# A change to a kernel

A Trainium2 kernel in raw Bass. Each change is traced through the code before it is run; then its result is given, and at the end why.

## The inputs

From the reference program:

~~~python
kernel_name = 'mk_conv_preact_d2_conv_nchw128_3c73a5'
~~~

The reference program's inputs, by name, type and shape:

~~~text
x: float32 [8, 128, 256, 256]
L0_conv_theta_s: float32 [128, 2]
L0_conv_w_dw: float32 [128]
L0_conv_w_pw: float32 [128, 128]
L1_conv_w_c1: float32 [128, 512]
L1_conv_b_c1: float32 [128]
L1_conv_bn1_g: float32 [128]
L1_conv_bn1_b: float32 [128]
L1_conv_dw_w: float32 [128, 1, 3, 3]
L1_conv_dw_b: float32 [128]
L1_conv_gn_g: float32 [128]
L1_conv_gn_b: float32 [128]
L1_conv_pw1_w: float32 [128, 128]
L1_conv_pw1_b: float32 [128]
L1_conv_pw2_w: float32 [128, 128]
L1_conv_pw2_b: float32 [128]
L1_conv_w_c2: float32 [512, 128]
L1_conv_b_c2: float32 [512]
L1_conv_bn2_g: float32 [512]
L1_conv_bn2_b: float32 [512]
~~~

## The kernel

This version passes the check below. Parts that the changes do not touch are left out, as marked.

~~~python
from contextlib import ExitStack
import concourse.bass as bass
from concourse import mybir
F32 = mybir.dt.float32
BF16 = mybir.dt.bfloat16
ALU = mybir.AluOpType
ACT = mybir.ActivationFunctionType
P = 128
B, H, W = 8, 256, 256
HH, HW = H // 2, W // 2
G = 4
BANK = 512
ROWS = 8
CH = ROWS * W
NCH = H // ROWS
SLOTS = 4
NG = NCH // SLOTS
HC = CH // 4
# ... lines 19 to 26 stand in the diff
assert HC == BANK and NCH % SLOTS == 0 and TILE == 2 * BANK
def preact_kernel(nc, x, theta_s, w_dw, w_pwT, w_c1T, b_c1, bn1_g, bn1_b, dw_w, dw_b, gn_g, gn_b,
                  pw1_wT, pw1_b, pw2_wT, pw2_b, w_c2T, b_c2, bn2_g, bn2_b, out):
    x1_dram = nc.dram_tensor("x1_dram", (B * NCH, P, CH), F32, kind="Internal").ap()
    y1_dram = nc.dram_tensor("y1_dram", (B * NT, P, TILE), F32, kind="Internal").ap()
    h2_dram = nc.dram_tensor("h2_dram", (B * NT, P, TILE), F32, kind="Internal").ap()
    with ExitStack() as ctx:
        def sb(name, shape, dt=F32):
            return ctx.enter_context(nc.sbuf_tensor(name, shape, dt))
        def sem(name):
            return ctx.enter_context(nc.semaphore(name))
        ident = sb("ident", [P, P])
        group_mean = sb("group_mean", [P, P])
        all_mean = sb("all_mean", [P, P])
# ... lines 41 to 48 left out
        taps = sb("taps", [P, 9])
        tap_diag = sb("tap_diag", [P, len(PE_TAPS), P])
        bdw = sb("bdw", [P, 1])
        gn = sb("gn", [P, 2])
        pw1T = sb("pw1T", [P, P])
        bpw1 = sb("bpw1", [P, 1])
        pw2T = sb("pw2T", [P, P])
        bpw2 = sb("bpw2", [P, 1])
        c2T = sb("c2T", [P, 4, P])
# ... lines 58 to 68 left out
        scale0, scale0r, q0, bias0 = (small[:, k:k + 1] for k in range(8, 12))
        pad_u = small[:, 12:13]
        q1, bias1, h_scale, h_bias = (small[:, k:k + 1] for k in range(13, 17))
        ln_scale, ln_shift, bias_pw1, h2_mean = (small[:, k:k + 1] for k in range(17, 21))
# ... lines 73 to 78 left out
        w_pw1b = sb("w_pw1b", [P, P])
        stats_x = sb("stats_x", [P, NCH * 4 * 6])
        sums_x1 = sb("sums_x1", [P, 2, NCH])
        stats_y1 = sb("stats_y1", [P, B * NCH * 6])
        stats_o = sb("stats_o", [P, NT * 2 * 6])
        gram = sb("gram", [P, P + 1])
# ... lines 85 to 87 left out
        def cut(n):
            at[0] += n
            assert at[0] <= 38500
            return arena[:, at[0] - n:at[0]]
        ring = cut((SLOTS * ROWS + 2) * W).rearrange("p (r c) -> p r c", c=W)
# ... lines 93 to 98 stand in the diff
        h_pad = cut((HH + 2) * (HW + 2)).rearrange("p (r c) -> p r c", c=HW + 2)
        o_all = cut(HH * HW).rearrange("p (r c) -> p r c", c=HW)
        y1_in = o_in = [cut(TILE) for _ in range(2)]
        a_buf = [cut(BANK) for _ in range(2)]
        h2_buf = [cut(BANK) for _ in range(2)]
        hT_buf = [cut(4 * (P + 1)).rearrange("p (k c) -> p k c", k=4) for _ in range(2)]
        at[0] = (SLOTS * ROWS + 2) * W
        h2_in = [cut(TILE) for _ in range(2)]
        g_buf = [cut(4 * HC).rearrange("p (q n) -> p q n", q=4) for _ in range(2)]
# ... lines 108 to 119 stand in the diff
        vec_ready, vec_done = sem("vec_ready"), sem("vec_done")
        shift_ready, c1_ready = sem("shift_ready"), sem("c1_ready")
# ... lines 122 to 134 stand in the diff
        hT_done, hT_ready = sem("hT_done"), sem("hT_ready")
        gram_done, gram_added = sem("gram_done"), sem("gram_added")
        c2_done, g_ready, s_done = sem("c2_done"), sem("g_ready"), sem("s_done")
        x1_stored = [sem(f"x1_stored{k}") for k in range(2)]
        y1_stored = [sem(f"y1_stored{k}") for k in range(2)]
        h2_stored = [sem(f"h2_stored{k}") for k in range(2)]
        out_stored = [sem(f"out_stored{s}") for s in range(SLOTS)]
        def nth(t, back=0):
            return t + (1 + LEAD - back)
        CONSTS = 7
        PARAMS = [(theta[:, :], theta_s), (wdw[:, :], w_dw), (pwT[:, :], w_pwT), (c1T[:, :, :], w_c1T),
                  (bc1[:, :], b_c1), (bn1[:, 0:1], bn1_g), (bn1[:, 1:2], bn1_b), (taps[:, :], dw_w),
                  (bdw[:, :], dw_b), (gn[:, 0:1], gn_g), (gn[:, 1:2], gn_b), (pw1T[:, :], pw1_wT),
                  (bpw1[:, :], pw1_b), (pw2T[:, :], pw2_wT), (bpw2[:, :], pw2_b), (c2T[:, :, :], w_c2T),
                  (bc2[:, :], b_c2), (bn2[:, 0, :], bn2_g), (bn2[:, 1, :], bn2_b)]
        def wait_alone(eng, value, *sems):
            for s_ in sems:
                eng.wait_ge(s_, value)
            eng.sem_inc(passed, 1)
        block = ctx.enter_context(nc.Block())
        @block.sync
# ... lines 156 to 202 stand in the diff
            def load_output_group(g):
                for s in range(SLOTS):
                    if s % 2 == 0:
                        sp.wait_ge(c2_done, nth(g * SLOTS + s, SLOTS - 1))
                        sp.dma_start(h2_in[s // 2], h2_dram[g * 2 + s // 2]).then_inc(h2_loaded[s // 2], 16)
                    if not isinstance(g, int):
                        sp.wait_ge(out_stored[s], g * 16)
# ... lines 210 to 217 left out
        def _(pool):
# ... lines 219 to 231 left out
            with pool.Fori(0, B) as b:
                with pool.Fori(0, NG) as g:
                    for s in range(SLOTS):
                        pool.wait_ge(out_ready, b * NCH + g * SLOTS + (s + 1))
                        pool.dma_start(out[b, :, bass.ds((g * SLOTS + s) * CH, CH)]
                                       .rearrange("p (r c) -> p r c", c=W), slot(s)).then_inc(out_stored[s], 16)
        @block.scalar
# ... lines 239 to 257 stand in the diff
                    k = s // 2
                    act.wait_ge(c1_done, nth(t))
                    if s % 2 == 0:
                        act.wait_ge(y1_stored[k], b * (16 * NG) + g * 16 + 16)
                        act.wait_ge(y1_counted, nth(t, SLOTS - 1))
                    nc.scalar.activation(y1_out[k][:, (s % 2) * HC:(s % 2 + 1) * HC], ps[:, s, :],
                                         ACT.Identity, bias=bias1).then_inc(y1_ready, 1)
                    if s % 2 == 1:
                        act.wait_ge(y1_ready, nth(t))
# ... lines 267 to 301 stand in the diff
            with act.Fori(0, B * NCH // 2) as i:
                for k in range(2):
                    act.wait_ge(c2_done, nth(i * 2 + k))
                    act.wait_ge(s_done, nth(i * 2 + k, 2))
                    for q in range(4):
                        last = nc.scalar.activation(g_buf[k][:, q, :], ps[:, 4 * k + q, :], ACT.Gelu,
                                                    bias=z_bias[:, q:q + 1], scale=z_scale[:, q:q + 1])
                    last.then_inc(g_ready, 1)
        @block.tensor
        def _(pe):
            mm = nc.tensor.matmul
            for counter in (conv_done, c1_done, dw_done, pw1_done, pw2_done, hT_done, gram_done, c2_done):
                pe.sem_inc(counter, LEAD)
            def channel_means(n, weights):
                pe.wait_ge(mom_ready, n)
                mm(ps_small[:, 0:2], weights[:, :], mom, start=True, stop=True).then_inc(gmom_ready, 1)
            def vector_product(n, weights, vec):
                pe.wait_ge(vec_ready, n)
                mm(ps_small[:, 4:5], weights, vec, start=True, stop=True).then_inc(vec_done, 1)
            def shift_group(b, g):
                for s in range(SLOTS):
# ... lines 323 to 399 stand in the diff
            mm(ps[:, 1, 0:P], h2_mean_row[:, 0, :], h2_mean_row[:, 1, :], start=True, stop=True).then_inc(cov_done, 1)
            pe.wait_ge(cov_ready, 3)
            mm(ps[:, 2, :], gram[:, 0:P], c2T[:, :, :], start=True, stop=True)
            for q in range(4):
                last = mm(ps[:, 3, q:q + 1], c2T[:, q, :], h2_mean, start=True, stop=True)
            last.then_inc(cov_done, 1)
            pe.wait_ge(cov_ready, 4)
            for q in range(4):
                last = mm(ps[:, 4, q:q + 1], cov_w[:, q, :], ones[:, 0:1], start=True, stop=True)
            last.then_inc(cov_done, 1)
            pe.wait_ge(bn2_ready, 1)
            with pe.Fori(0, B * NG) as g:
                for s in range(SLOTS):
# ... lines 413 to 415 left out
                    pe.wait_ge(g_ready, nth(g * SLOTS + s, 2))
                    for q in range(4):
                        last = mm(ps[:, 4 * k + q, :], c2T[:, q, :], h2_in[s // 2][:, k * HC:(k + 1) * HC],
                                  start=True, stop=True)
                    last.then_inc(c2_done, 1)
# ... lines 421 to 427 stand in the diff
                steps[0], steps[1] = base, 0
            def done(ins):
                steps[1] += 1
# ... lines 431 to 472 left out
            tt(c1H[:, 1, :], cov_w[:, 0, :], cov_w[:, 2, :], ALU.subtract)
            tt(c1H[:, 2, :], cov_w[:, 1, :], cov_w[:, 3, :], ALU.add)
            done(tt(c1H[:, 3, :], cov_w[:, 1, :], cov_w[:, 3, :], ALU.subtract))
            done(ts(c1H[:, :, :], c1H[:, :, :], 0.5, None, ALU.mult))
            for n, (dy, dx) in enumerate(PE_TAPS):
                ts(tap_diag[:, n, :], ident[:, :], taps[:, 3 * dy + dx:3 * dy + dx + 1], None, ALU.mult)
            nc.vector.memset(gram[:, :], 0.0).then_inc(setup_done, 1)
# ... lines 480 to 498 stand in the diff
                    op0=ALU.mult, op1=ALU.add).then_inc(u_up, 1)
# ... lines 500 to 532 stand in the diff
                    op0=ALU.mult, op1=ALU.add).then_inc(mom_ready, 1)
                normaliser(b * 2 + 1, b * 2 + 1)
                done(tt(scale0, center_w, rstd, ALU.mult))
                done(tt(scale0r, scale0, right, ALU.mult))
                done(tt(q0, wdw[:, :], rstd, ALU.mult))
                tt(q0, q0, gmom[:, 0:1], ALU.mult).then_inc(vec_ready, 1)
                ts(w_center[:, :], pwT[:, :], scale0, None, ALU.mult)
                ts(w_right[:, :], pwT[:, :], scale0r, None, ALU.mult)
                done(tt(pad_u, gmom[:, 0:1], inv_center_y, ALU.mult))
                for k in range(2):
                    for col in (0, W + 1):
                        ts(u_buf[k][:, :, col], ones[:, 0:ROWS], pad_u, None, ALU.mult)
                done(pad_row(0))
# ... lines 546 to 559 stand in the diff
                ts(mom, mom, 1.0 / (H * W), None, ALU.mult).then_inc(mom_ready, 1)
                normaliser(b * 2 + 2, b * 2 + 2)
                tt(q1, rstd, gmom[:, 0:1], ALU.mult).then_inc(vec_ready, 1)
                done(ts(w_c1b[:, :, :], c1H[:, :, :], rstd, None, ALU.mult))
                dve.wait_ge(vec_done, b * 2 + 2)
                stt(out=bias1, in0=ps_small[:, 4:5], scalar=-2.0, in1=bc1[:, :],
                    op0=ALU.mult, op1=ALU.add).then_inc(c1_ready, 1)
                with dve.Fori(0, NG) as g:
                    for s in range(SLOTS):
                        t = b * NCH + g * SLOTS + s
                        dve.wait_ge(y1_ready, nth(t))
# ... lines 571 to 576 stand in the diff
            done(nc.vector.bn_aggr(mom, stats_y1[:, :]))
            done(ts(tmp, mom[:, 1:2], 1.0, None, ALU.mult))
            root(2 * B + 1)
            done(tt(h_scale, bn1[:, 0:1], rstd, ALU.mult))
            done(tt(tmp, mom[:, 0:1], h_scale, ALU.mult))
            tt(h_bias, bn1[:, 1:2], tmp, ALU.subtract)
            for k in range(2):
                dve.wait_ge(y1_stored[k], 16 * (B * NT // 2) + 16)
            for edge in (0, HH + 1):
                nc.vector.memset(h_pad[:, edge, :], 0.0)
            for edge in (0, HW + 1):
                nc.vector.memset(h_pad[:, 1:HH + 1, edge], 0.0)
            for k in range(2):
                last = nc.vector.memset(hT_buf[k][:, :, P], 1.0)
# ... lines 591 to 626 stand in the diff
                stt(out=mom[:, 1:2], in0=mom[:, 0:1], scalar=mom[:, 0:1], in1=mom[:, 1:2],
                    op0=ALU.mult, op1=ALU.add).then_inc(mom_ready, 1)
                normaliser(b + (2 * B + 1), b + (2 * B + 2))
                done(tt(ln_scale, rstd, gn[:, 0:1], ALU.mult))
                done(stt(out=ln_shift, in0=bdw[:, :], scalar=gmom[:, 0:1], in1=ln_scale,
                         op0=ALU.subtract, op1=ALU.mult))
                tt(ln_shift, ln_shift, gn[:, 1:2], ALU.add).then_inc(vec_ready, 1)
# ... lines 634 to 652 stand in the diff
            dve.wait_ge(gram_added, nth(B * NT, 1))
            ts(h2_mean, gram[:, P:P + 1], 1.0 / count, None, ALU.mult).then_inc(cov_ready, 1)
            dve.wait_ge(cov_done, 1)
            ts(h2_mean_row[:, 0, :], ps[0:1, 0, 0:P], -1.0, None, ALU.mult)
            nc.vector.tensor_copy(h2_mean_row[:, 1, :], ps[0:1, 0, 0:P]).then_inc(cov_ready, 1)
            dve.wait_ge(cov_done, 2)
            stt(out=gram[:, 0:P], in0=gram[:, 0:P], scalar=1.0 / count, in1=ps[:, 1, 0:P],
                op0=ALU.mult, op1=ALU.add).then_inc(cov_ready, 1)
# ... lines 661 to 674 left out
            with dve.Fori(0, B * NG) as g:
                for s in range(SLOTS):
# ... lines 677 to 684 left out
                    cells = slot(s).rearrange("p (r a) c -> p a r c", a=2)
# ... lines 686 to 691 left out
                    for a in range(2):
# ... lines 693 to 695 left out
                        for e in range(2):
                            last = stt(out=pixels[:, e], in0=band, scalar=0.5 - e, in1=pixels[:, e],
# ... lines 698 to 740 left out
~~~

## The check

Each version is built for the chip and then run in the instruction-level simulator with its race detector on. The run must end, and the outputs must be finite and agree with the reference within bounds. A version can fail by a data race, a semaphore race, a deadlock, NaN or inf, wrong values, a read of memory that it has not written, or a refusal by the build. The simulator fills memory that was never written with NaN and refuses most reads of bytes that still belong to an earlier tile. The race detector takes semaphore waits and drains, with what follows from them, as order. Queue order serves between TensorE's matmuls and transposes, except in the row-tile case below; on another engine it does not order a compute instruction's write after an earlier compute instruction's read, whatever the distance. It also counts as data races, when nothing orders them, two engines on one PSUM bank and 32-partition quadrant, reads included; two matmuls from different row tiles of one tiling mode into one bank and quadrant; and two Pool instructions in which different Q7 cores both read or both write the same 16 partitions, the cores being counted from each operand's start partition. A wait on an engine's compute instruction covers its earlier compute instructions. Most reads of SBUF or PSUM bytes last written under another tensor's name are refused, padding included.

## Change 1, to the kernel above

~~~diff
--- before.py
+++ after.py
@@ -19,8 +19,10 @@
 TROWS = 8
 TILE = TROWS * HW
 NT = HH // TROWS
-PE_TAPS = [(0, 0), (0, 1), (0, 2), (1, 0)]
-DVE_TAPS = [(1, 1), (1, 2), (2, 0), (2, 1), (2, 2)]
+PE_TAPS = [(0, 0), (0, 1), (0, 2)]
+DVE_TAPS = [(1, 0), (1, 1), (1, 2), (2, 0), (2, 1), (2, 2)]
+ADDS = len(DVE_TAPS) - 1
+DW_LAG = 2
 EPS = 1e-5
 TINY = 2.0 ** -30
 LEAD = 4
@@ -93,6 +95,7 @@
         u_buf = [cut(ROWS * (W + 2)).rearrange("p (r c) -> p r c", c=W + 2) for _ in range(2)]
         v_buf = [cut(CH) for _ in range(2)]
         x1_buf = [cut(CH) for _ in range(2)]
+        ahead = [cut(CH) for _ in range(SLOTS)]
         squares = cut(CH // 2).bitcast(BF16)
         y1_out = [cut(TILE) for _ in range(2)]
         at[0] = 0
@@ -108,12 +111,15 @@
         s_buf = [cut(4 * HC).rearrange("p (q n) -> p q n", q=4) for _ in range(2)]
         ps = ctx.enter_context(nc.psum_tensor("ps", [P, 8, BANK], F32))
         ps_small = ps[:, 7, :]
+        def banks(k):
+            return ps[:, 4 * k:4 * k + 4, :].rearrange("p a n -> p (a n)")
         def slot(s, above=0, below=0):
             return ring[:, 1 + s * ROWS - above:1 + (s + 1) * ROWS + below, :]
         params_in = sem("params_in")
         passed = sem("passed")
         consts_made = sem("consts_made")
         setup_done = sem("setup_done")
+        primed = sem("primed")
         dve_step = sem("dve_step")
         mom_ready, gmom_ready = sem("mom_ready"), sem("gmom_ready")
         var_ready, std_ready = sem("var_ready"), sem("std_ready")
@@ -122,13 +128,15 @@
         bn1_ready, ln_ready, bn2_ready = sem("bn1_ready"), sem("ln_ready"), sem("bn2_ready")
         cov_ready, cov_done = sem("cov_ready"), sem("cov_done")
         slot_in = [sem(f"slot_in{s}") for s in range(SLOTS)]
-        u_up, u_done, v_done = sem("u_up"), sem("u_done"), sem("v_done")
+        ahead_in = [sem(f"ahead_in{s}") for s in range(SLOTS)]
+        u_up, v_done = sem("u_up"), sem("v_done")
         dw_acc, dw_counted = sem("dw_acc"), sem("dw_counted")
         halves_done, out_ready = sem("halves_done"), sem("out_ready")
         y1_loaded = [sem(f"y1_loaded{k}") for k in range(2)]
         h2_loaded = [sem(f"h2_loaded{k}") for k in range(2)]
         xe_loaded = [sem(f"xe_loaded{s}") for s in range(SLOTS)]
-        x_counted, conv_done, x1_ready, sq_done = sem("x_counted"), sem("conv_done"), sem("x1_ready"), sem("sq_done")
+        x_counted, x_in_psum, u_done = sem("x_counted"), sem("x_in_psum"), sem("u_done")
+        conv_done, x1_ready, sq_done = sem("conv_done"), sem("x1_ready"), sem("sq_done")
         c1_done, y1_ready, y1_counted = sem("c1_done"), sem("y1_ready"), sem("y1_counted")
         h_ready, dw_done, dw_taken = sem("h_ready"), sem("dw_done"), sem("dw_taken")
         pw1_done, a_ready, pw2_done, h2_ready = sem("pw1_done"), sem("a_ready"), sem("pw2_done"), sem("h2_ready")
@@ -156,47 +164,64 @@
         def _(sp):
             for dst, src in PARAMS:
                 sp.dma_start(dst, src).then_inc(params_in, 16)
-            def load_x(b, g, s, above=0, below=0):
+            def load_x_ahead(b, g, s):
+                sp.wait_ge(x_counted, nth(b * NCH + g * SLOTS + s, SLOTS))
+                sp.dma_start(ahead[s], x[b, :, bass.ds((g * SLOTS + s) * CH, CH)]).then_inc(ahead_in[s], 16)
+            def load_ring(b, g, s, first=False, last=False):
+                t = b * NCH + g * SLOTS + s
+                above, below = int(s == 0 and not first), int(s == SLOTS - 1 and not last)
+                wait_alone(sp, nth(t, SLOTS), x_in_psum)
+                sp.wait_ge(u_done, nth(t, SLOTS if s == SLOTS - 1 else SLOTS - 1))
                 sp.dma_start(slot(s, above, below),
                              x[b, :, bass.ds(((g * SLOTS + s) * ROWS - above) * W, (ROWS + above + below) * W)]
                              .rearrange("p (r c) -> p r c", c=W)).then_inc(slot_in[s], 16)
-            def load_shift_group(b, g, first=False, last=False):
-                for s in range(SLOTS):
-                    if first:
-                        sp.wait_ge(x_counted, nth(b * NCH + (NCH - SLOTS + s)))
-                    else:
-                        sp.wait_ge(x1_ready, nth(b * NCH + g * SLOTS + s, SLOTS))
-                    load_x(b, g, s, int(s == 0 and not first), int(s == SLOTS - 1 and not last))
-            with sp.Fori(0, B) as b:
-                wait_alone(sp, nth(b * NCH, 1), c1_done)
+            def load_group(b, g, following, first=False, last=False):
+                for s in range(SLOTS):
+                    load_ring(b, g, s, first, last)
+                    if following and not first:
+                        load_x_ahead(b + 1, g, s)
+                if following and first:
+                    sp.wait_ge(c1_done, nth(b * NCH, 1))
+                    for s in range(SLOTS):
+                        load_x_ahead(b + 1, g, s)
+            def load_image(b, following):
+                load_group(b, 0, following, first=True)
+                with sp.Fori(1, NG - 1) as g:
+                    load_group(b, g, following)
+                load_group(b, NG - 1, following, last=True)
+                wait_alone(sp, nth((b + 1 + int(following)) * NCH, 1), x_counted)
                 with sp.Fori(0, NG) as g:
                     for s in range(SLOTS):
-                        sp.wait_ge(x_counted, nth(b * NCH + g * SLOTS + s, SLOTS))
-                        load_x(b, g, s)
-                load_shift_group(b, 0, first=True)
-                with sp.Fori(1, NG - 1) as g:
-                    load_shift_group(b, g)
-                load_shift_group(b, NG - 1, last=True)
-                sp.wait_ge(x1_ready, nth(b * NCH, 1 - NCH))
-                wait_alone(sp, b * (16 * NCH // 2) + (16 * NCH // 2 + 16), *x1_stored)
-                with sp.Fori(0, NG) as g:
-                    for s in range(SLOTS):
-                        sp.wait_ge(c1_done, nth(b * NCH + g * SLOTS + s, SLOTS))
-                        sp.dma_start(slot(s), x1_dram[b * NCH + g * SLOTS + s]
-                                     .rearrange("p (r c) -> p r c", c=W)).then_inc(slot_in[s], 16)
+                        wait_alone(sp, nth(b * NCH + g * SLOTS + s, SLOTS), c1_done)
+                        sp.wait_ge(x1_stored[s % 2], b * (8 * NCH) + g * (8 * SLOTS) + (s // 2 * 16 + 32))
+                        sp.dma_start(ahead[s], x1_dram[b * NCH + g * SLOTS + s]).then_inc(ahead_in[s], 16)
+            with sp.Fori(0, NG) as g:
+                for s in range(SLOTS):
+                    load_x_ahead(0, g, s)
+            with sp.Fori(0, B - 1) as b:
+                load_image(b, following=True)
+            load_image(B - 1, following=False)
             for k in range(2):
                 sp.wait_ge(y1_stored[k], 16 * (B * NT // 2) + 16)
             sp.wait_ge(bn1_ready, 1)
-            with sp.Fori(0, B) as b:
+            def planes_step(b, i, new, old):
+                for k in range(2):
+                    j = i * 2 + k
+                    if new:
+                        sp.wait_ge(h_ready, nth(b * NT + j, 2))
+                        sp.dma_start(y1_in[k], y1_dram[b * NT + j]).then_inc(y1_loaded[k], 16)
+                    if old:
+                        for half in range(2):
+                            sp.wait_ge(h2_ready, nth((b - 1) * (2 * NT) + j * 2 + half))
+                            sp.dma_start(h2_dram[(b - 1) * NT + j, :, half * BANK:(half + 1) * BANK], h2_buf[half]
+                                         ).then_inc(h2_stored[half], 16)
+            def planes(b, new=True, old=True):
                 with sp.Fori(0, NT // 2) as i:
-                    for k in range(2):
-                        sp.wait_ge(h_ready, nth(b * NT + i * 2 + k, 2))
-                        sp.dma_start(y1_in[k], y1_dram[b * NT + i * 2 + k]).then_inc(y1_loaded[k], 16)
-                with sp.Fori(0, NT) as j:
-                    for k in range(2):
-                        sp.wait_ge(h2_ready, nth(b * (2 * NT) + j * 2 + k))
-                        sp.dma_start(h2_dram[b * NT + j, :, k * BANK:(k + 1) * BANK], h2_buf[k]
-                                     ).then_inc(h2_stored[k], 16)
+                    planes_step(b, i, new, old)
+            planes(0, old=False)
+            with sp.Fori(1, B) as b:
+                planes(b)
+            planes(B, new=False)
             for k in range(2):
                 sp.wait_ge(h2_stored[k], 16 * (B * NT) + 16)
             sp.wait_ge(bn2_ready, 1)
@@ -239,19 +264,39 @@
         def _(act):
             for stored in x1_stored + y1_stored + h2_stored:
                 act.sem_inc(stored, 16)
-            for counter in (sq_done, y1_ready, h_ready, a_ready, hT_ready, g_ready):
+            for counter in (x_in_psum, x1_ready, sq_done, y1_ready, h_ready, a_ready, hT_ready, g_ready):
                 act.sem_inc(counter, LEAD)
             def square_root(n):
                 act.wait_ge(var_ready, n)
                 nc.scalar.activation(std, var, ACT.Sqrt).then_inc(std_ready, 1)
-            def square_group(b, g):
-                for s in range(SLOTS):
-                    i = g * SLOTS + s
-                    act.wait_ge(x1_ready, nth(b * NCH + i))
-                    act.dma_start(x1_dram[b * NCH + i], x1_buf[s % 2]).then_inc(x1_stored[s % 2], 16)
-                    act.wait_ge(sq_done, nth(b * NCH + i, 1))
-                    nc.scalar.activation(squares, x1_buf[s % 2], ACT.Square,
-                                         accum_out=sums_x1[:, 1, bass.ds(i, 1)]).then_inc(sq_done, 1)
+            def put_x(b, g, s):
+                t = b * NCH + g * SLOTS + s
+                k = s % 2
+                act.wait_ge(slot_in[s], b * (16 * NG) + g * 16 + 16)
+                act.wait_ge(x1_ready, nth(t, 2))
+                nc.scalar.activation(banks(k), slot(s).rearrange("p r c -> p (r c)"), ACT.Identity,
+                                     bias=bias0).then_inc(x_in_psum, 1)
+            def take_x1(b, g, s):
+                i = g * SLOTS + s
+                t = b * NCH + i
+                k = s % 2
+                act.wait_ge(conv_done, nth(t))
+                act.wait_ge(x1_stored[k], b * (8 * NCH) + g * (8 * SLOTS) + (s // 2 * 16 + 16))
+                act.wait_ge(sq_done, nth(t, 2))
+                nc.scalar.activation(x1_buf[k], banks(k), ACT.Identity,
+                                     accum_out=sums_x1[:, 0, bass.ds(i, 1)]).then_inc(x1_ready, 1)
+                act.wait_ge(x1_ready, nth(t))
+                act.dma_start(x1_dram[t], x1_buf[k]).then_inc(x1_stored[k], 16)
+                act.wait_ge(sq_done, nth(t, 1))
+                nc.scalar.activation(squares, x1_buf[k], ACT.Square,
+                                     accum_out=sums_x1[:, 1, bass.ds(i, 1)]).then_inc(sq_done, 1)
+            def shift_group(b, g, first=False):
+                for s in range(SLOTS):
+                    put_x(b, g, s)
+                    if s:
+                        take_x1(b, g, s - 1)
+                    elif not first:
+                        take_x1(b, g - 1, SLOTS - 1)
             def y1_group(b, g):
                 for s in range(SLOTS):
                     t = b * NCH + g * SLOTS + s
@@ -267,35 +312,51 @@
                         act.dma_start(y1_dram[b * NT + g * 2 + k], y1_out[k]).then_inc(y1_stored[k], 16)
             with act.Fori(0, B) as b:
                 square_root(b * 2 + 1)
-                with act.Fori(0, NG) as g:
-                    square_group(b, g)
+                act.wait_ge(shift_ready, b + 1)
+                shift_group(b, 0, first=True)
+                with act.Fori(1, NG) as g:
+                    shift_group(b, g)
+                take_x1(b, NG - 1, SLOTS - 1)
                 square_root(b * 2 + 2)
                 act.wait_ge(c1_ready, b + 1)
                 with act.Fori(0, NG) as g:
                     y1_group(b, g)
             square_root(2 * B + 1)
             act.wait_ge(bn1_ready, 1)
-            with act.Fori(0, B) as b:
-                act.wait_ge(h2_ready, nth(b * (2 * NT), 1))
-                with act.Fori(0, NT // 2) as i:
-                    for k in range(2):
-                        act.wait_ge(y1_loaded[k], b * (16 * NT // 2) + i * 16 + 16)
-                        nc.scalar.activation(h_pad[:, bass.ds((i * 2 + k) * TROWS + 1, TROWS), 1:HW + 1],
+            def planes_step(b, i, new, old):
+                for k in range(2):
+                    j = i * 2 + k
+                    n = (b - 1) * (2 * NT) + j * 2
+                    if old:
+                        for half in range(2):
+                            act.wait_ge(pw1_done, nth(n + half))
+                            act.wait_ge(pw2_done, nth(n + half, 2))
+                            nc.scalar.activation(a_buf[half], ps[:, half, :], ACT.Gelu,
+                                                 bias=bias_pw1).then_inc(a_ready, 1)
+                        act.wait_ge(h2_ready, nth(n + 1))
+                    if new:
+                        act.wait_ge(y1_loaded[k], b * (8 * NT) + i * 16 + 16)
+                        nc.scalar.activation(h_pad[:, bass.ds(j * TROWS + 1, TROWS), 1:HW + 1],
                                              y1_in[k].rearrange("p (r c) -> p r c", c=HW), ACT.Gelu,
                                              bias=h_bias, scale=h_scale).then_inc(h_ready, 1)
-                square_root(b + (2 * B + 2))
-                act.wait_ge(ln_ready, b + 1)
-                with act.Fori(0, NT) as j:
-                    n = b * (2 * NT) + j * 2
-                    for k in range(2):
-                        act.wait_ge(pw1_done, nth(n + k))
-                        act.wait_ge(pw2_done, nth(n + k, 2))
-                        nc.scalar.activation(a_buf[k], ps[:, k, :], ACT.Gelu, bias=bias_pw1).then_inc(a_ready, 1)
-                    for k in range(2):
-                        act.wait_ge(hT_done, nth(n + k))
-                        act.wait_ge(gram_done, nth(b * NT + j, 1))
-                        nc.scalar.activation(hT_buf[k][:, :, 0:P], ps[:, 4 + k, :].rearrange("p (k c) -> p k c", k=4),
-                                             ACT.Copy).then_inc(hT_ready, 1)
+                    if old:
+                        for half in range(2):
+                            act.wait_ge(hT_done, nth(n + half))
+                            act.wait_ge(gram_done, nth((b - 1) * NT + j, 1))
+                            nc.scalar.activation(hT_buf[half][:, :, 0:P],
+                                                 ps[:, 4 + half, :].rearrange("p (k c) -> p k c", k=4),
+                                                 ACT.Copy).then_inc(hT_ready, 1)
+            def planes(b, new=True, old=True):
+                if old:
+                    act.wait_ge(ln_ready, b)
+                with act.Fori(0, NT // 2) as i:
+                    planes_step(b, i, new, old)
+                if new:
+                    square_root(b + (2 * B + 2))
+            planes(0, old=False)
+            with act.Fori(1, B) as b:
+                planes(b)
+            planes(B, new=False)
             act.wait_ge(var_ready, 3 * B + 2)
             nc.scalar.activation(z_std[:, :], z_tmp, ACT.Sqrt).then_inc(std_ready, 1)
             act.wait_ge(bn2_ready, 1)
@@ -323,77 +384,118 @@
                     t = b * NCH + g * SLOTS + s
                     k = s % 2
                     pe.wait_ge(v_done, t + 1)
-                    pe.wait_ge(x1_ready, nth(t, 2))
+                    pe.wait_ge(x_in_psum, nth(t))
                     for r in range(4):
                         mm(ps[:, 4 * k + r, :], w_center[:, :], v_buf[k][:, r * BANK:(r + 1) * BANK],
-                           start=True, stop=False)
+                           start=False, stop=False, skip_group_check=True)
                         last = mm(ps[:, 4 * k + r, :], w_right[:, :], u_buf[k][:, 2 * r:2 * r + 2, 2:W + 2],
-                                  start=False, stop=True)
+                                  start=False, stop=True, skip_group_check=True)
                     last.then_inc(conv_done, 1)
-            def c1_group(b, g):
+            def c1_group(b, g, last_image):
                 for s in range(SLOTS):
                     t = b * NCH + g * SLOTS + s
-                    pe.wait_ge(slot_in[s], b * (48 * NG) + g * 16 + (32 * NG + 16))
+                    pe.wait_ge(ahead_in[s], b * (32 * NG) + g * 16 + ((16 if last_image else 32) * NG + 16))
                     pe.wait_ge(y1_ready, nth(t, SLOTS))
-                    cells = slot(s).rearrange("p (r a) (c e) -> p a e r c", a=2, e=2)
+                    cells = ahead[s].rearrange("p (r a c e) -> p a e r c", a=2, c=HW, e=2)
                     for q in range(4):
                         last = mm(ps[:, s, :], w_c1b[:, q, :], cells[:, q // 2, q % 2, :, :],
                                   start=(q == 0), stop=(q == 3))
                     last.then_inc(c1_done, 1)
-            pe.wait_ge(setup_done, 1)
-            with pe.Fori(0, B) as b:
+            def prime(bank):
+                return mm(ps[:, bank, :], ident[:, :], c2T[:, :, :], start=True, stop=True)
+            def image(b, last_image=False):
                 channel_means(b * 2 + 1, group_mean)
                 vector_product(b * 2 + 1, pwT[:, :], q0)
-                wait_alone(pe, b + 1, shift_ready)
-                with pe.Fori(0, NG) as g:
+                pe.wait_ge(shift_ready, b + 1)
+                prime(7).then_inc(primed, 1)
+                pe.wait_ge(primed, b + 2)
+                shift_group(b, 0)
+                with pe.Fori(1, NG) as g:
                     shift_group(b, g)
                 channel_means(b * 2 + 2, group_mean)
                 vector_product(b * 2 + 2, c1T[:, 0, :], q1)
                 wait_alone(pe, b + 1, c1_ready)
                 with pe.Fori(0, NG) as g:
-                    c1_group(b, g)
-            def dw_tile(b, j, last_tile=False):
+                    c1_group(b, g, last_image)
+            pe.wait_ge(setup_done, 1)
+            for bank in range(7):
+                last = prime(bank)
+            last.then_inc(primed, 1)
+            with pe.Fori(0, B - 1) as b:
+                image(b)
+            image(B - 1, last_image=True)
+            def first_conv(b, j, back):
+                n = b * (2 * NT) + j * 2
+                pe.wait_ge(gram_added, nth(b * NT + j, back))
+                for half in range(2):
+                    pe.wait_ge(a_ready, nth(n + half, 2))
+                    mm(ps[:, half, :], w_pw1b[:, :], o_all[:, bass.ds(j * TROWS + 4 * half, 4), :],
+                       start=True, stop=True).then_inc(pw1_done, 1)
+            def second_conv(b, j):
+                n = b * (2 * NT) + j * 2
+                for half in range(2):
+                    pe.wait_ge(a_ready, nth(n + half))
+                    pe.wait_ge(h2_ready, nth(n + half, 2))
+                    mm(ps[:, 2 + half, :], pw2T[:, :], a_buf[half], start=True, stop=True).then_inc(pw2_done, 1)
+            def turn_h2(b, j):
+                n = b * (2 * NT) + j * 2
+                for half in range(2):
+                    pe.wait_ge(h2_ready, nth(n + half))
+                    pe.wait_ge(hT_ready, nth(n + half, 2))
+                    for c in range(4):
+                        last = nc.tensor.transpose(ps[:, 4 + half, c * P:(c + 1) * P],
+                                                   h2_buf[half][:, c * P:(c + 1) * P], ident[:, :])
+                    last.then_inc(hT_done, 1)
+            def gram_tile(b, j):
+                n = b * (2 * NT) + j * 2
+                for half in range(2):
+                    pe.wait_ge(hT_ready, nth(n + half))
+                    for c in range(4):
+                        last = mm(ps[:, 0, 0:P + 1], hT_buf[half][:, c, 0:P], hT_buf[half][:, c, :],
+                                  start=(half == 0 and c == 0), stop=(half == 1 and c == 3))
+                last.then_inc(gram_done, 1)
+            def dw_half(b, j, half, last_tile=False):
                 pe.wait_ge(h_ready, nth(b * NT + j, 0 if last_tile else -1))
-                for k in range(2):
-                    pe.wait_ge(dw_taken, nth(b * (2 * NT) + j * 2 + k, 2))
-                    for n, (dy, dx) in enumerate(PE_TAPS):
-                        last = mm(ps[:, 6 + k, :], tap_diag[:, n, :],
-                                  h_pad[:, bass.ds(j * TROWS + (4 * k + dy), 4), dx:dx + HW],
-                                  start=(n == 0), stop=(n == len(PE_TAPS) - 1))
-                    last.then_inc(dw_done, 1)
+                pe.wait_ge(dw_taken, nth(b * (2 * NT) + j * 2 + half, 2))
+                for n, (dy, dx) in enumerate(PE_TAPS):
+                    last = mm(ps[:, 6 + half, :], tap_diag[:, n, :],
+                              h_pad[:, bass.ds(j * TROWS + (4 * half + dy), 4), dx:dx + HW],
+                              start=(n == 0), stop=(n == len(PE_TAPS) - 1))
+                last.then_inc(dw_done, 1)
+            def planes_step(b, j, new, old):
+                early = isinstance(j, int)
+                if old:
+                    first_conv(b - 1, j, back=1 if early and j == 0 else 2)
+                if new and not early:
+                    dw_half(b, j - DW_LAG, 0)
+                if old:
+                    second_conv(b - 1, j)
+                if new and not early:
+                    dw_half(b, j - DW_LAG, 1)
+                if old and not (early and j == 0):
+                    gram_tile(b - 1, j - 1)
+                if old:
+                    turn_h2(b - 1, j)
+            def planes(b, new=True, old=True):
+                if old:
+                    pe.wait_ge(ln_ready, b)
+                for j in range(DW_LAG):
+                    planes_step(b, j, new, old)
+                with pe.Fori(DW_LAG, NT) as j:
+                    planes_step(b, j, new, old)
+                if old:
+                    gram_tile(b - 1, NT - 1)
+                if new:
+                    for j in range(NT - DW_LAG, NT):
+                        for half in range(2):
+                            dw_half(b, j, half, last_tile=(j == NT - 1))
+                    channel_means(b + (2 * B + 1), all_mean)
+                    vector_product(b + (2 * B + 1), pw1T[:, :], ln_shift)
             pe.wait_ge(bn1_ready, 1)
-            with pe.Fori(0, B) as b:
-                wait_alone(pe, nth(b * NT, 1), gram_added)
-                with pe.Fori(0, NT - 1) as j:
-                    dw_tile(b, j)
-                dw_tile(b, NT - 1, last_tile=True)
-                channel_means(b + (2 * B + 1), all_mean)
-                vector_product(b + (2 * B + 1), pw1T[:, :], ln_shift)
-                wait_alone(pe, b + 1, ln_ready)
-                with pe.Fori(0, NT) as j:
-                    n = b * (2 * NT) + j * 2
-                    for k in range(2):
-                        pe.wait_ge(a_ready, nth(n + k, 2))
-                        mm(ps[:, k, :], w_pw1b[:, :], o_all[:, bass.ds(j * TROWS + 4 * k, 4), :],
-                           start=True, stop=True).then_inc(pw1_done, 1)
-                    for k in range(2):
-                        pe.wait_ge(a_ready, nth(n + k))
-                        pe.wait_ge(h2_ready, nth(n + k, 2))
-                        mm(ps[:, 2 + k, :], pw2T[:, :], a_buf[k], start=True, stop=True).then_inc(pw2_done, 1)
-                    for k in range(2):
-                        pe.wait_ge(h2_ready, nth(n + k))
-                        pe.wait_ge(hT_ready, nth(n + k, 2))
-                        for c in range(4):
-                            last = nc.tensor.transpose(ps[:, 4 + k, c * P:(c + 1) * P],
-                                                       h2_buf[k][:, c * P:(c + 1) * P], ident[:, :])
-                        last.then_inc(hT_done, 1)
-                    pe.wait_ge(gram_added, nth(b * NT + j, 1))
-                    for k in range(2):
-                        pe.wait_ge(hT_ready, nth(n + k))
-                        for c in range(4):
-                            last = mm(ps[:, 6, 0:P + 1], hT_buf[k][:, c, 0:P], hT_buf[k][:, c, :],
-                                      start=(k == 0 and c == 0), stop=(k == 1 and c == 3))
-                    last.then_inc(gram_done, 1)
+            planes(0, old=False)
+            with pe.Fori(1, B) as b:
+                planes(b)
+            planes(B, new=False)
             pe.wait_ge(cov_ready, 1)
             mm(ps[0:1, 0, 0:P], h2_mean, ident[:, :], start=True, stop=True).then_inc(cov_done, 1)
             pe.wait_ge(cov_ready, 2)
@@ -421,7 +523,7 @@
         @block.vector
         def _(dve):
             stt, ts, tt = nc.vector.scalar_tensor_tensor, nc.vector.tensor_scalar, nc.vector.tensor_tensor
-            for counter in (x_counted, x1_ready, y1_counted, dw_taken, h2_ready, gram_added, s_done):
+            for counter in (x_counted, u_done, y1_counted, dw_taken, h2_ready, gram_added, s_done):
                 dve.sem_inc(counter, LEAD)
             steps = [0, 0]
             def start_steps(base):
@@ -480,19 +582,18 @@
             dve.wait_ge(setup_done, 1)
             SETUP_STEPS = 23
             assert steps[1] == SETUP_STEPS
-            def count_x_group(b, g):
-                for s in range(SLOTS):
-                    dve.wait_ge(slot_in[s], b * (48 * NG) + g * 16 + 16)
-                    rows = slot(s).rearrange("p r c -> p (r c)")
-                    for r in range(4):
-                        last = nc.vector.bn_stats(stats_x[:, bass.ds((g * SLOTS + s) * 24 + 6 * r, 6)],
-                                                  rows[:, r * BANK:(r + 1) * BANK])
-                    last.then_inc(x_counted, 1)
-            def shift_rows(b, g, s, last_group=False):
+            def count_x(b, g, s):
+                seen = g * 16 + 16 if isinstance(b, int) else (b - 1) * (32 * NG) + g * 16 + (16 * NG + 16)
+                dve.wait_ge(ahead_in[s], seen)
+                for r in range(4):
+                    last = nc.vector.bn_stats(stats_x[:, bass.ds((g * SLOTS + s) * 24 + 6 * r, 6)],
+                                              ahead[s][:, r * BANK:(r + 1) * BANK])
+                last.then_inc(x_counted, 1)
+            def shift_rows(b, g, s):
                 t = b * NCH + g * SLOTS + s
                 k = s % 2
                 for near in range(s, min(s + 2, SLOTS)):
-                    dve.wait_ge(slot_in[near], b * (48 * NG) + g * 16 + (16 * NG + 16))
+                    dve.wait_ge(slot_in[near], b * (16 * NG) + g * 16 + 16)
                 dve.wait_ge(conv_done, nth(t, 2))
                 u = u_buf[k][:, :, 1:W + 1]
                 stt(out=u, in0=ring[:, s * ROWS:(s + 1) * ROWS, :], scalar=up, in1=slot(s),
@@ -500,33 +601,19 @@
                 dve.wait_ge(u_up, t + 1)
                 stt(out=u, in0=ring[:, s * ROWS + 2:(s + 1) * ROWS + 2, :], scalar=down, in1=u,
                     op0=ALU.mult, op1=ALU.add).then_inc(u_done, 1)
-                dve.wait_ge(u_done, t + 1)
+                dve.wait_ge(u_done, nth(t))
                 stt(out=v_buf[k].rearrange("p (r c) -> p r c", c=W), in0=u_buf[k][:, :, 0:W], scalar=left, in1=u,
                     op0=ALU.mult, op1=ALU.add).then_inc(v_done, 1)
-            def make_x1(b, g, s):
-                i = g * SLOTS + s
-                t = b * NCH + i
-                k = s % 2
-                dve.wait_ge(conv_done, nth(t))
-                dve.wait_ge(x1_stored[k], b * (8 * NCH) + g * (8 * SLOTS) + (s // 2 * 16 + 16))
-                dve.wait_ge(sq_done, nth(t, 2))
-                stt(out=x1_buf[k], in0=ps[:, 4 * k:4 * k + 4, :].rearrange("p a n -> p (a n)"), scalar=bias0,
-                    in1=slot(s).rearrange("p r c -> p (r c)"), op0=ALU.add, op1=ALU.add,
-                    accum_out=sums_x1[:, 0, bass.ds(i, 1)]).then_inc(x1_ready, 1)
-            def shift_group(b, g, first=False):
+            def shift_group(b, g, following):
                 for s in range(SLOTS):
                     shift_rows(b, g, s)
-                    if s:
-                        make_x1(b, g, s - 1)
-                    elif not first:
-                        make_x1(b, g - 1, SLOTS - 1)
+                    if following:
+                        count_x(b + 1, g, s)
             def pad_row(row):
                 return ts(ring[:, row, :], ones[:, :], gmom[:, 0:1], None, ALU.mult)
             IMAGE_STEPS = 26
-            with dve.Fori(0, B) as b:
+            def image(b, following=True):
                 start_steps(b * IMAGE_STEPS + SETUP_STEPS)
-                with dve.Fori(0, NG) as g:
-                    count_x_group(b, g)
                 wait_alone(dve, nth(b * NCH, 1 - NCH), x_counted)
                 done(nc.vector.bn_aggr(mom, stats_x[:, :]))
                 stt(out=mom[:, 1:2], in0=mom[:, 0:1], scalar=mom[:, 0:1], in1=mom[:, 1:2],
@@ -546,14 +633,11 @@
                 dve.wait_ge(vec_done, b * 2 + 1)
                 done(ts(bias0, ps_small[:, 4:5], -1.0, None, ALU.mult))
                 ts(tmp, bias0, 1.0, None, ALU.mult).then_inc(shift_ready, 1)
-                dve.wait_ge(shift_ready, b + 1)
-                shift_group(b, 0, first=True)
-                with dve.Fori(1, NG - 1) as g:
-                    shift_group(b, g)
-                dve.wait_ge(v_done, b * NCH + (NCH - SLOTS))
+                wait_alone(dve, b + 1, shift_ready)
+                with dve.Fori(0, NG - 1) as g:
+                    shift_group(b, g, following)
                 done(pad_row(SLOTS * ROWS + 1))
-                shift_group(b, NG - 1)
-                make_x1(b, NG - 1, SLOTS - 1)
+                shift_group(b, NG - 1, following)
                 dve.wait_ge(x1_ready, nth(b * NCH, 1 - NCH))
                 dve.wait_ge(sq_done, nth(b * NCH, 1 - NCH))
                 done(nc.vector.tensor_reduce(mom, sums_x1[:, :, :], mybir.AxisListType.X, ALU.add))
@@ -571,6 +655,12 @@
                         nc.vector.bn_stats(stats_y1[:, bass.ds(t * 6, 6)],
                                            y1_out[s // 2][:, (s % 2) * HC:(s % 2 + 1) * HC]
                                            ).then_inc(y1_counted, 1)
+            with dve.Fori(0, NG) as g:
+                for s in range(SLOTS):
+                    count_x(0, g, s)
+            with dve.Fori(0, B - 1) as b:
+                image(b)
+            image(B - 1, following=False)
             assert steps[1] == IMAGE_STEPS
             start_steps(B * IMAGE_STEPS + SETUP_STEPS)
             dve.wait_ge(y1_counted, nth(B * NCH, 1))
@@ -591,36 +681,62 @@
             last.then_inc(bn1_ready, 1)
             dve.wait_ge(bn1_ready, 1)
             MIDDLE = B * IMAGE_STEPS + SETUP_STEPS + steps[1]
-            def dw_tile(b, j, last_tile=False):
-                n = b * (2 * NT) + j * 2
-                chain = b * (NT * 8) + j * 8
+            def dw_half(b, j, half, last_tile=False):
+                n = b * (2 * NT) + j * 2 + half
+                chain = b * (NT * 2 * ADDS) + j * (2 * ADDS) + half * ADDS
                 dve.wait_ge(h_ready, nth(b * NT + j, 0 if last_tile else -1))
+                o = o_all[:, bass.ds(j * TROWS + 4 * half, 4), :]
                 for i, (dy, dx) in enumerate(DVE_TAPS):
-                    for k in range(2):
-                        o = o_all[:, bass.ds(j * TROWS + 4 * k, 4), :]
-                        h = h_pad[:, bass.ds(j * TROWS + (4 * k + dy), 4), dx:dx + HW]
-                        w = taps[:, 3 * dy + dx:3 * dy + dx + 1]
-                        if i == 0:
-                            dve.wait_ge(dw_done, nth(n + k))
-                            stt(out=o, in0=h, scalar=w, in1=ps[:, 6 + k, :].rearrange("p (r c) -> p r c", c=HW),
-                                op0=ALU.mult, op1=ALU.add).then_inc(dw_taken, 1)
-                            continue
-                        if i == 1:
-                            dve.wait_ge(dw_taken, nth(n + k))
-                        else:
-                            dve.wait_ge(dw_acc, chain + (2 * (i - 2) + k + 1))
+                    h = h_pad[:, bass.ds(j * TROWS + (4 * half + dy), 4), dx:dx + HW]
+                    w = taps[:, 3 * dy + dx:3 * dy + dx + 1]
+                    if i == 0:
+                        dve.wait_ge(dw_done, nth(n))
+                        stt(out=o, in0=h, scalar=w, in1=ps[:, 6 + half, :].rearrange("p (r c) -> p r c", c=HW),
+                            op0=ALU.mult, op1=ALU.add).then_inc(dw_taken, 1)
+                        dve.wait_ge(dw_taken, nth(n))
+                    else:
                         stt(out=o, in0=h, scalar=w, in1=o, op0=ALU.mult, op1=ALU.add).then_inc(dw_acc, 1)
-                for k in range(2):
-                    dve.wait_ge(dw_acc, chain + (6 + k + 1))
-                    nc.vector.bn_stats(stats_o[:, bass.ds(j * 12 + 6 * k, 6)],
-                                       o_all[:, bass.ds(j * TROWS + 4 * k, 4), :].rearrange("p r c -> p (r c)")
-                                       ).then_inc(dw_counted, 1)
+                        dve.wait_ge(dw_acc, chain + i)
+                nc.vector.bn_stats(stats_o[:, bass.ds(j * 12 + 6 * half, 6)],
+                                   o.rearrange("p r c -> p (r c)")).then_inc(dw_counted, 1)
+            def make_h2(b, j):
+                for half in range(2):
+                    n = b * (2 * NT) + j * 2 + half
+                    dve.wait_ge(pw2_done, nth(n))
+                    dve.wait_ge(h2_stored[half], b * (16 * NT) + j * 16 + 16)
+                    dve.wait_ge(hT_done, nth(n, 2))
+                    stt(out=h2_buf[half].rearrange("p (r c) -> p r c", c=HW),
+                        in0=ps[:, 2 + half, :].rearrange("p (r c) -> p r c", c=HW), scalar=bpw2[:, :],
+                        in1=h_pad[:, bass.ds(j * TROWS + (4 * half + 1), 4), 1:HW + 1],
+                        op0=ALU.add, op1=ALU.add).then_inc(h2_ready, 1)
+            def add_gram(b, j):
+                dve.wait_ge(gram_done, nth(b * NT + j))
+                dve.wait_ge(gram_added, nth(b * NT + j, 1))
+                tt(gram[:, :], gram[:, :], ps[:, 0, 0:P + 1], ALU.add).then_inc(gram_added, 1)
+            def planes_step(b, j, new, old):
+                early = isinstance(j, int)
+                if new and not early:
+                    dw_half(b, j - DW_LAG, 0)
+                if old:
+                    make_h2(b - 1, j)
+                if old and not (early and j == 0):
+                    add_gram(b - 1, j - 1)
+                if new and not early:
+                    dw_half(b, j - DW_LAG, 1)
             PLANE_STEPS = 13
-            with dve.Fori(0, B) as b:
+            def planes(b, new=True, old=True):
+                for j in range(DW_LAG):
+                    planes_step(b, j, new, old)
+                with dve.Fori(DW_LAG, NT) as j:
+                    planes_step(b, j, new, old)
+                if old:
+                    add_gram(b - 1, NT - 1)
+                if not new:
+                    return
+                for j in range(NT - DW_LAG, NT):
+                    for half in range(2):
+                        dw_half(b, j, half, last_tile=(j == NT - 1))
                 start_steps(b * PLANE_STEPS + MIDDLE)
-                with dve.Fori(0, NT - 1) as j:
-                    dw_tile(b, j)
-                dw_tile(b, NT - 1, last_tile=True)
                 wait_alone(dve, b * (2 * NT) + 2 * NT, dw_counted)
                 done(nc.vector.bn_aggr(mom, stats_o[:, :]))
                 done(tt(mom[:, 0:1], mom[:, 0:1], bdw[:, :], ALU.add))
@@ -634,19 +750,10 @@
                 done(ts(w_pw1b[:, :], pw1T[:, :], ln_scale, None, ALU.mult))
                 dve.wait_ge(vec_done, b + (2 * B + 1))
                 tt(bias_pw1, ps_small[:, 4:5], bpw1[:, :], ALU.add).then_inc(ln_ready, 1)
-                with dve.Fori(0, NT) as j:
-                    n = b * (2 * NT) + j * 2
-                    for k in range(2):
-                        dve.wait_ge(pw2_done, nth(n + k))
-                        dve.wait_ge(h2_stored[k], b * (16 * NT) + j * 16 + 16)
-                        dve.wait_ge(hT_done, nth(n + k, 2))
-                        stt(out=h2_buf[k].rearrange("p (r c) -> p r c", c=HW),
-                            in0=ps[:, 2 + k, :].rearrange("p (r c) -> p r c", c=HW), scalar=bpw2[:, :],
-                            in1=h_pad[:, bass.ds(j * TROWS + (4 * k + 1), 4), 1:HW + 1],
-                            op0=ALU.add, op1=ALU.add).then_inc(h2_ready, 1)
-                    dve.wait_ge(gram_done, nth(b * NT + j))
-                    dve.wait_ge(gram_added, nth(b * NT + j, 1))
-                    tt(gram[:, :], gram[:, :], ps[:, 6, 0:P + 1], ALU.add).then_inc(gram_added, 1)
+            planes(0, old=False)
+            with dve.Fori(1, B) as b:
+                planes(b)
+            planes(B, new=False)
             assert steps[1] == PLANE_STEPS
             start_steps(MIDDLE + B * PLANE_STEPS)
             count = float(B * HH * HW)
~~~

### Trace

1. The hunks, in order.
 - Taps: PE_TAPS 3, DVE_TAPS 6, so `ADDS` = 5; `DW_LAG` = 2.
 - Arena: `ahead`, four CH buffers. Helper `banks(k)` spans PSUM banks 4k..4k+3.
 - Semaphores: `primed`, `ahead_in`, `x_in_psum`; `u_done` gets LEAD.
 - SP: ring loads, ahead loads for image b+1, x1 reloaded into `ahead`, merged `planes`.
 - ACT: `put_x` writes x into banks 0-3 or 4-7, `take_x1` reads them; merged `planes`.
 - PE: shift matmuls with `start=False`, `prime(bank)`, c1 from `ahead`; plane steps, gram moved from bank 6 to bank 0.
 - DVE: `count_x` from `ahead`, no `make_x1`; `dw_half`, `make_h2`, `add_gram`.

2. Space, in fp32 elements. Phase one: ring 8704, u 4128, v 4096, x1 4096, ahead 8192, squares 1024, y1_out 2048, together 32288, under 38500. The phase-two cuts do not change. This closes on `assert at[0] <= 38500`.

3. `ahead_in` counts, with NG = 8, so 128 per slot per image load. Does c1 of image 0 wait for the right load? Before it, slot s receives x of images 0 and 1 (256), then x1. The wait is `b*(32*NG) + g*16 + (32*NG+16)` = 272 at g=0, the first x1 load. For the last image the 16*NG term applies, because no following x is loaded. `count_x(b+1)` in image 0 waits for 144 at g=0, the first load of image 1. The counts agree.

4. Reuse of `ahead`. `load_x_ahead` waits on `x_counted` four back, and group 0 of the next image also waits on `c1_done`, `nth(b*NCH, 1)`, the whole previous image. The x1 reload waits for all counts and then for `c1_done` four back. Its `x1_stored` value at b=0, g=0, s=0 is 32: the initial 16 plus the first store. Closed.

5. Ring. Slot s is overwritten after `x_in_psum` four back and `u_done` three back (four for slot 3). At t=4 (slot 0), `nth(4,3)` = 6 = LEAD+2, so tiles 0 and 1 have finished u; tile 1's `up` read is the last reader of slot 0's bottom row. Row 33 is read only by slot 3. `pad_row(33)` follows the `u_done` wait inside `shift_rows` of group NG-2. Closed.

6. Can SP and DVE block each other? DVE in group 0 waits on `ahead_in` for image 1. SP issues those loads after the four ring loads and a `c1_done` value that image 0 meets from LEAD. In group 1, ring slot 0 needs `u_done` of tile 1, which needs only `ahead` 0 and ring slots 1 and 2, already loaded. No cycle appears.

7. Accumulation on ACT data. The Trainium skill's PSUM page says ScalarE writes do not touch the `has_written` bits and that a matmul without `first_mm` adds only where the bit is set. Banks 0-6 are primed once over all 512 columns. c1 rewrites whole banks 0-3, leaving their bits set. Bank 7 also holds `ps_small`, whose `start=True` matmuls clear the bank's bits and set a few columns, hence `prime(7)` per image. The values scheme holds if the prime comes before ACT's x.

8. Is `prime(7)` ordered before ACT's write of bank 7? PE: `pe.wait_ge(shift_ready, b + 1)`, then `prime(7).then_inc(primed, 1)`. ACT: `act.wait_ge(shift_ready, b + 1)`, then `put_x(b, 0, 0)` into banks 0-3, then `put_x(b, 0, 1)` into `banks(1)`, banks 4-7, bank 7 included. The waits in `put_x` are `slot_in[1]` at 16, a DMA count, and `x1_ready` at `nth(1, 2)` = 4, which equals LEAD and passes at once for b=0. `take_x1(b, 0, 0)`, the first ACT wait on `conv_done`, comes after `put_x(b, 0, 1)`.
 `primed` is waited on only by PE itself, `pe.wait_ge(primed, b + 2)`. Both engines are released by the same `shift_ready` increment, and nothing passes from the prime to ACT. Could `slot_in[1]` carry the order? SP's `load_ring` waits only on `x_in_psum` and `u_done`, neither of which follows the prime.
 So a TensorE write and a ScalarE write to bank 7, all quadrants, are unordered. In the other order the prime would also replace x with `ident @ c2T`. The primes of banks 0-6 come before `channel_means`, whose completion DVE uses before `shift_ready`; those are ordered. The fault stands for bank 7, in image 0.

9. The rest of the shift loop. From t=2 on, `put_x` waits for `x1_ready` two back, after `take_x1` has read the bank. The matmul waits for `x_in_psum`. Closed.

10. Planes: h_pad. ACT writes tile j of image b after `h2_ready` `nth(n+1)`, so the residual read of old tile j has finished. `dw_half(b, j-2)` needs rows up to tile j-1's first row, and `h_ready` with back -1 gives that tile. Closed.

11. Planes: o_all. DVE writes tile j-2 after `dw_done` of that half; PE issued the old image's `first_conv(j-2)` earlier, and a wait covers PE's earlier instructions. Closed.

12. Gram in bank 0. In the loop, `first_conv(j)` waits for `gram_added` `nth(.., 2)`, tiles up to j-2, then writes bank 0. `second_conv(j)` waits for `a_ready`, so ACT has read bank 0 before `gram_tile(j-1)` writes it. For a middle trip j=8, gram 6 is added before gram 7 is written. Closed inside the loop.

13. The tail. After step NT-1 = 15, PE runs `gram_tile(b - 1, NT - 1)` with no `first_conv` between, so no `gram_added` wait. Its only wait is `hT_ready` of tile 15, which follows `hT_done`, in turn following `h2_ready` of tile 15. DVE issues `make_h2(b-1, 15)` before `add_gram(b-1, 14)`, so `h2_ready` does not cover that read. ACT's extra wait is `gram_done` of tile 14, a PE count. Thus the write of gram 15 into bank 0 is unordered with DVE's read of gram 14: a second race, later in the program.

14. Weighing. Counts, space and progress close. Two PSUM pairs lack an order: `prime(7)` against `put_x(b, 0, 1)` in image 0, and the last gram tile against `add_gram`. The first is met earlier and lacks an ordering edge on every schedule. The forecast is a data race on PSUM bank 7 between PE and ACT.

Verdict before the run: it fails with a data race (chance of passing: 5 in 100).

### Result

The version failed with a data race.

~~~text
PsumBankConflict: PSUM bank conflict (core 0): Activation WRITE(ps) and the earlier PE WRITE(ps) both use PSUM bank 7, partitions 0-31, and nothing orders them: the earlier instruction is PE instruction #10 and engine Activation is only synchronized with PE instructions through #9.
Prior Instruction I-1612 :  PE Matmult wait:S[shift_ready]>=R[PE_tmp_1609] out=[dt.float32@ps_set+3584:[[4096, 128], [1, 512]]] in=[dt.float32@c2T_set:[[512, 128], [1, 512]], dt.float32@ident_set:[[128, 128], [1, 128]]] start_tensor_calc=True stop_tensor_calc=True tile_size=(128, 128) tile_position=(0, 0)  update:S[primed]++1
Current Instruction I-991 : ACT Activation wait:S[x1_ready]>=R[Activation_tmp_988] out=[dt.float32@ps_set+2048:[[4096, 128], [1, 2048]]] in=[dt.float32@arena_set+2304:[[38500, 128], [1, 2048]], dt.float32@small_set+11:[[40, 128], [1, 1]], 1, 0] func=ActivationFunctionType.Identity  update:S[x_in_psum]++1
~~~

## Trying a fix

Step 8 found this: PE #10 is `prime(7)`, and ACT I-991 is `put_x(b, 0, 1)`, ordered only through PE #9. ACT must wait for `primed` at `b + 2`, which includes `shift_ready`. Step 13's bank 0 tail needs `gram_added` through tile 14.

~~~diff
--- before.py
+++ after.py
@@ -313,5 +313,5 @@
             with act.Fori(0, B) as b:
                 square_root(b * 2 + 1)
-                act.wait_ge(shift_ready, b + 1)
+                act.wait_ge(primed, b + 2)
                 shift_group(b, 0, first=True)
                 with act.Fori(1, NG) as g:
@@ -485,4 +485,5 @@
                     planes_step(b, j, new, old)
                 if old:
+                    pe.wait_ge(gram_added, nth(b * NT, 2))
                     gram_tile(b - 1, NT - 1)
                 if new:
~~~

The first group of primes gives `primed` 1, and `prime(7)` of image b gives `b + 2`. PE issues it after `shift_ready`, so `bias0` stays ordered for ACT. In the tail, `nth(b * NT, 2)` is the count after tile 14 of the old image. DVE reaches that add without needing tile 15's gram, so no cycle follows. The remaining risk is a later fault in the merged loops that the first race hid. Chance of passing: 80 in 100.

The patched version passed the check.

The run confirms that the patched version passes; it was not run on a chip. It cures the bank 7 fault. `put_x(b, 0, 0)`, which writes only banks 0-3, now also waits for `prime(7)`, so that overlap is given up. No run tested the `gram_added` hunk alone, but the code calls for it: it closes the tail of step 13 and leaves the loop's waits as they were. The printed lines show no other place to mend.

## Why change 1 failed

The deciding rule is in the check and on the PSUM page of the Trainium skill: TensorE and ScalarE must be kept apart on a bank and quadrant. The page gives `PSUM_COLLISION` and damaged data if they overlap. A chip is therefore exposed, though ACT first runs `put_x(b, 0, 0)`, and no run shows whether the two writes meet there. Before the change ACT wrote none of these banks, and `start=True` needed no prime.

The trace in hindsight. Step 8 decided it, with the right pair, bank and missing edge. The recount agrees: 32288 elements, waits of 272 and 144, `nth(4,3)` = 6, `nth(1,2)` = 4. Step 8 places the fault in image 0; the same edge is missing at later images too, since at b = 1 `x1_ready` needs only image 0's tiles.

The first message settles the bank 7 pair. No run shows the second race of step 13, but the code supports it. Before the change, the wait on `gram_added` at `nth(b * NT + j, 1)` stood ahead of each tile's gram matmuls. The patched version puts that order back for the last tile: with b the new image, `nth(b * NT, 2)` is 16b + 3, the count once tile 14 of image b - 1 is added.

To carry over. When an engine starts pre-loading PSUM banks that TensorE first primes, check that its first write to each bank after a prime is ordered after the prime's completion, either by a wait on it or through the completion of a later PE instruction, as banks 0-6 are here. A semaphore that only releases both engines does not order one against the other. For a software-pipelined loop, recheck the drain, where a wait that the next trip's first step supplied can be missing.
